# A change to a kernel

A Trainium2 kernel in raw Bass. Each change is traced through the code before it is run; then its result is given, and at the end why.

## The inputs

From the reference program:

~~~python
kernel_name = 'mk_xattn_ffn_d1_seqx_r4_1e96a1'
~~~

The reference program's inputs, by name, type and shape:

~~~text
x: float32 [4, 512, 256]
ctx_1024: float32 [4, 512, 256]
L0_xattn_Wq: float32 [256, 256]
L0_xattn_Wk: float32 [256, 256]
L0_xattn_Wv: float32 [256, 256]
L0_ffn_router_w: float32 [256, 64]
L0_ffn_router_b: float32 [64]
L0_ffn_w1: float32 [64, 256, 64]
L0_ffn_b1: float32 [64, 64]
L0_ffn_w2: float32 [64, 64, 256]
L0_ffn_b2: float32 [64, 256]
L0_ffn_sw1: float32 [2, 256, 512]
L0_ffn_sb1: float32 [2, 512]
L0_ffn_sw2: float32 [2, 512, 256]
L0_ffn_sb2: float32 [2, 256]
~~~

## The kernel

This version passes the check below. Parts that the changes do not touch are left out, as marked.

~~~python
from contextlib import ExitStack
import numpy as np
import concourse.bass as bass
from concourse import mybir
F32 = mybir.dt.float32
F32R = mybir.dt.float32r
ALU = mybir.AluOpType
ACT = mybir.ActivationFunctionType
AX_X = mybir.AxisListType.X
P = 128
GAMMA, THETA, SCALE_BASE, EPS = 0.96875, 10000.0, 512.0, 1e-5
TOP = 8
def build(nc, x, ctxT, wqkv, router_w, router_b, w_ffn, b1T, b2, sb2T, ident, table_q, table_k, decay, out):
    _, BT, D = x.shape
    B, _, KT, L = ctxT.shape
    E = router_w.shape[2]
    CHUNKS = w_ffn.shape[0]
    TURNS = CHUNKS // 2
    ROUTED = E // 2
    H = P // 2
    LT = L // P
    T = B * L
    HALF = T // 2
    BLK = 512
    NBLK = HALF // BLK
    HT = HALF // P
    assert 2 * E == P and D == 256 and KT == 2 and L == BLK and NBLK == 2 and BT == B * LT
    cw_dram = nc.dram_tensor("cw_by_expert", [E, T], F32, kind="Internal").ap()
    with ExitStack() as st:
        def sb(name, shape, dt=F32):
            return st.enter_context(nc.sbuf_tensor(name, shape, dt))
        def sem(name):
            return st.enter_context(nc.semaphore(name))
        ps = [st.enter_context(nc.psum_tensor(f"ps{i}", [P, 2, BLK], F32)) for i in range(4)]
        x_sb = sb("x_sb", [P, BT, D])
        xn_hi = sb("xn_hi", [P, KT, T], F32R)
        xn_lo = sb("xn_lo", [P, KT, T], F32R)
        id_sb = sb("id_sb", [P, P])
        cT = sb("cT", [P, 2, KT, L])
        tabq_sb = sb("tabq_sb", [P, 2, L])
        tabk_sb = sb("tabk_sb", [P, 2, L])
# ... lines 42 to 49 left out
        xn2 = sb("xn2", [P, LT, D])
# ... lines 51 to 56 left out
        rot_q = [outT[:, i, :].rearrange("p (s l) -> p s l", l=L) for i in range(2)]
        rot_k = [cwb[:, i, :].rearrange("p (s l) -> p s l", l=L) for i in range(2)]
        v = sb("v", [P, LT, D])
        SOFF = [sum(L - P * j for j in range(m)) for m in range(LT + 1)]
# ... lines 61 to 66 left out
        rstd = sb("rstd", [P, 2, LT])
        shift = sb("shift", [P, 2, LT])
# ... lines 69 to 98 left out
        s_ident, s_tabq, s_tabk, s_decay = sem("s_ident"), sem("s_tabq"), sem("s_tabk"), sem("s_decay")
        s_w = [sem(f"s_win{i}") for i in range(3)]
        s_rw, s_rb, s_small = sem("s_rw"), sem("s_rb"), sem("s_small")
        s_x = [sem(f"s_xin{b}") for b in range(B)]
        s_ctx = [sem(f"s_ctxin{b}") for b in range(B)]
        s_whi, s_wlo, s_rwhi, s_rwlo = sem("s_whi"), sem("s_wlo"), sem("s_rwhi"), sem("s_rwlo")
        s_mh, s_sb2s = sem("s_mh"), sem("s_sb2s")
        s_b2hi, s_b2hilo = sem("s_b2hi"), sem("s_b2hilo")
        s_st1, s_mv1, s_ve1, s_rs1, s_sh1, s_xn = (
            sem("s_st1"), sem("s_mv1"), sem("s_ve1"), sem("s_rs1"), sem("s_sh1"), sem("s_xn"))
        s_pxT, s_xThi, s_xTlo = sem("s_pxT"), sem("s_xThi"), sem("s_xTlo")
        s_cThi, s_cTlo = sem("s_cThi"), sem("s_cTlo")
        s_pq, s_pk, s_pv = sem("s_pq"), sem("s_pk"), sem("s_pv")
        s_rotq, s_rotk, s_q, s_k, s_v = sem("s_rotq"), sem("s_rotk"), sem("s_q"), sem("s_k"), sem("s_v")
        s_ps, s_sc = sem("s_ps"), sem("s_sc")
        s_po, s_x2 = sem("s_po"), sem("s_x2")
        s_st2, s_mv2, s_ve2, s_rs2, s_sh2, s_xn2 = (
            sem("s_st2"), sem("s_mv2"), sem("s_ve2"), sem("s_rs2"), sem("s_sh2"), sem("s_xn2"))
        s_px2T, s_x2Thi, s_x2Tlo = sem("s_px2T"), sem("s_x2Thi"), sem("s_x2Tlo")
        s_lgp = sem("s_lgp")
        s_plg, s_lg, s_lmax, s_lsh, s_ex = sem("s_plg"), sem("s_lg"), sem("s_lmax"), sem("s_lsh"), sem("s_ex")
        s_top, s_rest, s_sel, s_tsum, s_rsum, s_cw = (
            sem("s_top"), sem("s_rest"), sem("s_sel"), sem("s_tsum"), sem("s_rsum"), sem("s_cw"))
        s_pcw, s_cwT, s_cwhi, s_cwlo = sem("s_pcw"), sem("s_cwT"), sem("s_cwhi"), sem("s_cwlo")
        s_cwout = [sem(f"s_cwout{b}") for b in range(B)]
# ... lines 124 to 132 left out
        def f32(ap):
            return ap.bitcast(F32)
        def three(pe, dst, l_hi, l_lo, r_hi, r_lo, first, last):
            pe.matmul(dst, l_hi, r_lo, start=first, stop=False)
            pe.matmul(dst, l_lo, r_hi, start=False, stop=False)
            return pe.matmul(dst, l_hi, r_hi, start=False, stop=last)
        def score_ps(m):
            n = L - m * P
            return ps[0][:, m, 0:n] if m < 2 else ps[1][:, 0, (m - 2) * 2 * P:(m - 2) * 2 * P + n]
# ... lines 142 to 150 left out
        @block.sync
        def _(sp):
            def load_x(b):
                sp.dma_start(x_sb[:, b * LT:(b + 1) * LT, :], x[:, b * LT:(b + 1) * LT, :]).then_inc(s_x[b], 16)
            def load_w(i):
                sp.dma_start(w_raw[:, i], wqkv[:, i]).then_inc(s_w[i], 16)
            load_w(1)
            sp.dma_start(cT[:, 0], ctxT[0]).then_inc(s_ctx[0], 16)
            load_x(0)
            load_w(2)
            sp.dma_start(id_sb[:], ident).then_inc(s_ident, 16)
            sp.dma_start(tabk_sb[:], table_k).then_inc(s_tabk, 16)
            load_x(1)
            load_w(0)
            sp.dma_start(tabq_sb[:], table_q).then_inc(s_tabq, 16)
            sp.dma_start(cT[:, 1], ctxT[1]).then_inc(s_ctx[1], 16)
            sp.dma_start(decay_sb[:], decay).then_inc(s_decay, 16)
            sp.dma_start(rw_raw[:], router_w).then_inc(s_rw, 16)
            sp.dma_start(rb_sb[:], router_b.partition_broadcast(P)).then_inc(s_rb, 16)
            for i in range(NBLK):
                sp.dma_start(b1_sb[:, i], b1T).then_inc(s_small, 16)
            sp.dma_start(sb2_sb[:], sb2T).then_inc(s_small, 16)
            for i in range(2):
                sp.dma_start(b2_raw[i * E:(i + 1) * E, :], b2).then_inc(s_small, 16)
            for b in range(2, B):
                load_x(b)
                sp.wait_ge(s_cTlo, b - 1)
                sp.dma_start(cT[:, b % 2], ctxT[b]).then_inc(s_ctx[b], 16)
            def load_w1(c, slot):
                sp.dma_start(w1_raw[:, slot], w_ffn[bass.ds(c, 1), :, 0:KT * P]
                             .rearrange("o p (k h) -> p (o k) h", k=KT)).then_inc(s_w1in[slot], 16)
            def step(half, i, first, shared):
                for slot in range(2):
                    c = i * 2 + slot
                    g = c + half * CHUNKS
                    ahead = (c + 1) % CHUNKS if isinstance(c, int) else c + 1
                    if not (half and isinstance(c, int) and c == CHUNKS - 1):
                        if not (half == 0 and first and slot == 0):
                            sp.wait_ge(s_w1lo, g)
                        load_w1(ahead, 1 - slot)
                    if not (first and half == 0):
                        sp.wait_ge(s_w2lo, g - 1)
                    sp.dma_start(w2_raw[:, slot], w_ffn[bass.ds(c, 1), :, KT * P:]
                                 .rearrange("o p n -> p (o n)")).then_inc(s_w2in[slot], 16)
                    if shared:
                        continue
                    if first and slot == 0:
                        for b in range(half * NBLK, (half + 1) * NBLK):
                            sp.wait_ge(s_cwout[b], 16)
                        if half == 0:
                            sp.wait_ge(s_k, B)
                    if not (first and half == 0):
                        sp.wait_ge(s_hcw, NBLK * (c + half * ROUTED - 1))
                    for e in range(2):
                        sp.dma_start(cwb[e * H:(e + 1) * H, slot, :],
                                     cw_dram[bass.ds(c * 2 + e, 1), half * HALF:(half + 1) * HALF]
                                     .broadcast_to([H, HALF])).then_inc(s_cwb[slot], 16)
# ... lines 208 to 210 left out
            for n in range(NBLK, 2 * NBLK):
                sp.wait_ge(s_y, n + 1)
                rows = slice(n * LT, (n + 1) * LT)
                sp.dma_start(out[:, rows], x_sb[:, rows]).then_inc(s_store[1], 16)
            sp.wait_ge(s_store[1], 16 * NBLK)
        @block.tensor
        def _(pe):
            def transpose_x(b, dst):
                pe.wait_ge(s_xn, b + 1)
                for k in range(KT):
                    for t in range(LT):
                        last = pe.transpose(dst[:, k, t * P:(t + 1) * P], xn[:, t, k * P:(k + 1) * P], id_sb[:])
                last.then_inc(s_pxT, 1)
            def project(which, dst, src_hi, src_lo, done):
                for par in range(2):
                    for k in range(KT):
                        cols = slice(par * P, (par + 1) * P)
                        last = three(pe, dst[:, par, :], w_hi[:, which, k, cols], w_lo[:, which, k, cols],
                                     src_hi[:, k, :], src_lo[:, k, :], k == 0, k == KT - 1)
                last.then_inc(done, 1)
            def project_q(b):
                pe.wait_ge(s_xTlo, b + 1)
                if b >= 1:
                    pe.wait_ge(s_sc, 2 * b - 1)
                project(0, ps[0], xT_hi, xT_lo, s_pq)
            def project_k(b):
                pe.wait_ge(s_cTlo, b + 1)
                if b >= 1:
                    pe.wait_ge(s_sc, 2 * b)
                project(1, ps[1], cT_hi, cT_lo, s_pk)
            def project_v(b):
                if b >= 1:
                    pe.wait_ge(s_x2, b)
                for t in range(LT):
                    for k in range(KT):
                        rows = slice(t * P, (t + 1) * P)
                        last = three(pe, ps[3][:, t // 2, (t % 2) * D:(t % 2 + 1) * D], cT_hi[:, k, rows],
                                     cT_lo[:, k, rows], w_hi[:, 2, k, :], w_lo[:, 2, k, :], k == 0, k == KT - 1)
                last.then_inc(s_pv, 1)
            def scores(b, pair):
                for m in (2 * pair, 2 * pair + 1):
                    for par in range(2):
                        last = pe.matmul(score_ps(m), k_[:, par, m * P:(m + 1) * P], q[:, par, m * P:L],
                                         start=par == 0, stop=par == 1)
                last.then_inc(s_ps, 1)
            def attend(b):
                pe.wait_ge(s_sc, 2 * b + 2)
                pe.wait_ge(s_v, b + 1)
                for t in range(LT):
                    for m in range(t + 1):
                        at = SOFF[m] + (t - m) * P
                        last = pe.matmul(ps[3][:, t // 2, (t % 2) * D:(t % 2 + 1) * D], sc[:, at:at + P],
                                         v[:, m, :], start=m == 0, stop=m == t)
                last.then_inc(s_po, 1)
            def transpose_x2(b):
                pe.wait_ge(s_xn2, b + 1)
                if b >= 1:
                    pe.wait_ge(s_lg, b)
                if b == B - 2:
                    pe.wait_ge(s_cwlo, 1)
                for k in range(KT):
                    for t in range(LT):
                        last = pe.transpose(ps[2][:, k, t * P:(t + 1) * P], xn2[:, t, k * P:(k + 1) * P], id_sb[:])
                last.then_inc(s_px2T, 1)
            def logits(b):
                pe.wait_ge(s_x2Tlo, b + 1)
                if b == 0:
                    pe.wait_ge(s_rwlo, 1)
                for t in range(LT):
                    rows = slice(b * L + t * P, b * L + (t + 1) * P)
                    dst = ps[2][:, 0, t * 2 * E:(t + 1) * 2 * E]
                    for k in range(KT):
                        pe.matmul(dst, xn_hi[:, k, rows], rw[:, k].rearrange("p h e -> p (h e)"),
                                  start=k == 0, stop=False)
                        last = pe.matmul(dst[:, 0:E], xn_lo[:, k, rows], rw[:, k, 0, :],
                                         start=False, stop=k == KT - 1)
                last.then_inc(s_plg, 1)
            def transpose_cw(b, dst):
                pe.wait_ge(s_cw, b + 1)
                for t in range(LT):
                    last = pe.transpose(dst[:, t * P:(t + 1) * P], cw[:, b % 2, t], id_sb[:])
                last.then_inc(s_pcw, 1)
            pe.wait_ge(s_wlo, 1)
            project_k(0)
            pe.wait_ge(s_ident, 16)
            transpose_x(0, ps[2])
            pe.wait_ge(s_wlo, 2)
            project_v(0)
            pe.wait_ge(s_wlo, 3)
            project_q(0)
            pe.wait_ge(s_rotk, 1)
            transpose_x(1, ps[1])
            for b in range(B):
                pe.wait_ge(s_q, b + 1)
                pe.wait_ge(s_k, b + 1)
                scores(b, 0)
                pe.wait_ge(s_xTlo, min(b + 2, B))
                scores(b, 1)
                if b == B - 1:
                    transpose_cw(1, ps[1][:, 1, :])
                if b >= 1:
                    transpose_x2(b - 1)
                if b + 1 < B:
                    project_q(b + 1)
                    project_k(b + 1)
                attend(b)
                if b >= 1:
                    logits(b - 1)
                if b == B - 2:
                    transpose_cw(0, ps[2][:, 1, :])
                if b + 2 < B:
                    pe.wait_ge(s_rotk, b + 2)
                    transpose_x(b + 2, ps[1])
                if b + 1 < B:
                    project_v(b + 1)
            def up(half, slot):
# ... lines 327 to 332 left out
            def down_part(slot, g, k, n, end):
                cols = slice(k * P, (k + 1) * P)
                return three(pe, ps[2 + k][:, n, :], w2_hi[:, slot, cols], w2_lo[:, slot, cols],
                             h_hi[:, slot, n, :], h_lo[:, slot, n, :], False, end)
# ... lines 337 to 345 left out
            def bias(half, k):
                for n in range(NBLK):
                    rows = slice(half * HALF + n * BLK, half * HALF + (n + 1) * BLK)
                    dst, cols = ps[2 + k][:, n, :], slice(k * P, (k + 1) * P)
                    pe.matmul(dst, b2_hilo[:, cols], cw_hi[:, rows], start=True, stop=False)
                    pe.matmul(dst, b2_hilo[0:E, cols], cw_lo[:, rows], start=False, stop=False)
# ... lines 352 to 359 left out
                            last = pe.transpose(ps[1 + n][:, t // 2, (t % 2) * D + k * P:(t % 2) * D + (k + 1) * P],
                                                outT[:, k, at:at + P], id_sb[:])
                    last.then_inc(s_pout, 1)
            def first_down():
                transpose_x2(B - 1)
                pe.wait_ge(s_x2, B)
                pe.wait_ge(s_cwlo, B - 2)
                pe.wait_ge(s_b2hilo, 2)
                bias(0, 1)
                pe.wait_ge(s_w2lo, 1)
                pe.wait_ge(s_hlo, 1)
                down_part(0, 0, 1, 0, False)
                logits(B - 1)
                pe.wait_ge(s_hlo, 2)
                down_part(0, 0, 1, 1, False)
                pe.wait_ge(s_lg, B)
                bias(0, 0)
                for n in range(NBLK):
                    last = down_part(0, 0, 0, n, False)
                last.then_inc(s_down, 1)
            def step(half, i, first, shared):
                for slot in range(2):
                    c = i * 2 + slot
                    g = c + half * CHUNKS
                    pe.wait_ge(s_w1lo, g + 1)
                    if not first:
                        pe.wait_ge(s_silu, NBLK * (g - 1))
                    elif half and slot == 0:
                        pe.wait_ge(s_cwhi, B)
                        pe.wait_ge(s_cwlo, B)
                    elif half:
                        pe.wait_ge(s_y, 1)
                    up(half, slot)
                    if first and slot == 0:
                        if half:
                            output(0)
                        continue
                    if first and half == 0:
                        first_down()
                        continue
                    if first:
                        pe.wait_ge(s_y, 2)
                        for k in range(KT):
                            bias(half, k)
                    elif half == 0 and isinstance(c, int) and c == CHUNKS - 1:
                        pe.wait_ge(s_silu, NBLK * g)
                        for j in range(NBLK):
                            transpose_cw(NBLK + j, ps[0][:, j, :])
                    down(1 - slot, g - 1, False)
# ... lines 409 to 413 left out
        def _(act):
            def w_split(i):
                act.wait_ge(s_w[i], 16)
                act.copy(w_hi[:, i], w_raw[:, i]).then_inc(s_whi, 1)
            def ctx_hi(b):
                act.wait_ge(s_ctx[b], 16)
                if b >= 1:
                    act.wait_ge(s_pv, b)
                act.copy(cT_hi[:], cT[:, b % 2]).then_inc(s_cThi, 1)
            def x_hi(b, src):
                act.wait_ge(s_pxT, b + 1)
                if b >= 1:
                    act.wait_ge(s_pq, b)
                act.copy(xT_hi[:], src[:]).then_inc(s_xThi, 1)
            def normalise(b, which, dst, s_shift, s_used, s_done):
                act.wait_ge(s_shift, b + 1)
                if b >= 1:
                    act.wait_ge(s_used, b)
                for t in range(LT):
                    last = act.activation(dst[:, t, :], x_sb[:, b * LT + t, :], ACT.Identity,
                                          bias=shift[:, which, t:t + 1], scale=rstd[:, which, t:t + 1])
                last.then_inc(s_done, 1)
            def v_copy(b):
                act.wait_ge(s_pv, b + 1)
                if b >= 1:
                    act.wait_ge(s_po, b)
                act.copy(v[:], ps[3][:].rearrange("p a (t d) -> p (a t) d", d=D)).then_inc(s_v, 1)
            def x2_hi(b):
                act.wait_ge(s_px2T, b + 1)
                act.copy(xn_hi[:, :, b * L:(b + 1) * L], ps[2][:]).then_inc(s_x2Thi, 1)
            def exps(b):
                act.wait_ge(s_lsh, b + 1)
                if b >= 2:
                    act.wait_ge(s_sel, b - 1)
                act.activation(ex[:, b % 2], lsh[:, b % 2], ACT.Exp).then_inc(s_ex, 1)
            def cw_copy(b, src):
                act.wait_ge(s_pcw, b + 1)
                if b >= 2:
                    act.wait_ge(s_cwout[b - 2], 16)
                act.copy(cwT[:, b % 2], src[0:E, :]).then_inc(s_cwT, 1)
            def cw_split(b, src):
                act.copy(cw_hi[:, b * L:(b + 1) * L], src).then_inc(s_cwhi, 1)
            def w1_split(slot, load):
                act.wait_ge(s_w1in[slot], load * 16)
                act.copy(w1_hi[:, slot], w1_raw[:, slot]).then_inc(s_w1hi, 1)
            def w2_split(slot, load):
                act.wait_ge(s_w2in[slot], load * 16)
                act.copy(w2_hi[:, slot], w2_raw[:, slot]).then_inc(s_w2hi, 1)
            w_split(1)
            ctx_hi(0)
            w_split(2)
            normalise(0, 0, xn, s_sh1, s_pxT, s_xn)
            w_split(0)
            x_hi(0, ps[2])
            normalise(1, 0, xn, s_sh1, s_pxT, s_xn)
            v_copy(0)
            x_hi(1, ps[1])
            ctx_hi(1)
            act.wait_ge(s_rw, 16)
            act.copy(rw[:, :, 0, :], rw_raw[:]).then_inc(s_rwhi, 1)
            act.wait_ge(s_small, 80)
            act.copy(b2_hi[:], b2_raw[:]).then_inc(s_b2hi, 1)
            act.copy(b2_hilo[0:E], b2_raw[0:E]).then_inc(s_b2hilo, 1)
            for b in range(B):
                if b + 2 < B:
                    normalise(b + 2, 0, xn, s_sh1, s_pxT, s_xn)
                if b == B - 1:
                    cw_copy(1, ps[1][:, 1, :])
                    cw_split(1, ps[1][:, 1, :])
                if b >= 1:
                    x2_hi(b - 1)
                if b + 2 < B:
                    x_hi(b + 2, ps[1])
                if b == B - 2:
                    cw_copy(0, ps[2][:, 1, :])
                    cw_split(0, ps[2][:, 1, :])
                if 1 <= b < B - 1:
                    exps(b - 1)
                if b + 1 < B:
                    v_copy(b + 1)
                if b + 2 < B:
                    ctx_hi(b + 2)
                if b == B - 1:
                    act.preload_act_table(ACT.Silu)
                normalise(b, 1, xn2, s_sh2, s_px2T, s_xn2)
                if b == 1:
                    w1_split(0, 1)
                    w1_split(1, 1)
                    w2_split(0, 1)
            def step(half, i, first, shared):
                for slot in range(2):
                    c = i * 2 + slot
                    g = c + half * CHUNKS
                    turn = i + half * TURNS
                    end = half and isinstance(c, int) and i == TURNS - 1
                    for n in range(NBLK):
                        act.wait_ge(s_up, NBLK * g + n + 1)
                        if first and half == 0:
                            act.wait_ge(s_ps, 2 * B)
                        else:
                            act.wait_ge(s_hlo, NBLK * (g - 2) + n + 1)
                        act.activation(h[:, slot, n], ps[slot][:, n, :], ACT.Silu,
                                       bias=b1_sb[:, n, bass.ds(c, 1)]).then_inc(s_silu, 1)
                    if not end:
                        w1_split(slot, turn + 2)
                    if half == 0 and isinstance(c, int) and c == CHUNKS - 1:
                        for j in range(NBLK):
                            cw_copy(NBLK + j, ps[0][:, j, :])
                    for n in range(NBLK):
                        if shared:
                            act.wait_ge(s_silu, NBLK * g + n + 1)
                        else:
                            act.wait_ge(s_hcw, NBLK * (c + half * ROUTED) + n + 1)
                        if not (first and half == 0):
                            act.wait_ge(s_down, g - 1)
                        act.copy(h_hi[:, slot, n], h[:, slot, n]).then_inc(s_hhi, 1)
                    if not (end and slot):
                        if not (first and half == 0 and slot == 0):
                            act.wait_ge(s_down, g)
                        w2_split(1 - slot, turn + 1 + slot)
                    if first and half == 0 and slot == 0:
                        x2_hi(B - 1)
                    if half == 0 and isinstance(i, int) and i == ROUTED // 2 and slot == 0:
                        for b in range(NBLK, B):
                            exps(b)
                        act.preload_act_table(ACT.Silu)
# ... lines 540 to 555 left out
        def _(dve):
            def stats_of(b, which, s_st, s_mv, s_ve, s_shift):
                if b >= 1:
                    dve.wait_ge(s_shift, b)
                for t in range(LT):
                    dve.bn_stats(stats[:, which, t, :], x_sb[:, b * LT + t, :]).then_inc(s_st, 1)
                dve.wait_ge(s_st, LT * (b + 1))
                for t in range(LT):
                    dve.bn_aggr(mv[:, which, t, :], stats[:, which, t, :]).then_inc(s_mv, 1)
                dve.wait_ge(s_mv, LT * (b + 1))
                dve.tensor_scalar(neg_mean[:, which, :], mv[:, which, :, 0], -1.0, None, ALU.mult)
                dve.tensor_scalar(veps[:, which, :], mv[:, which, :, 1], EPS, None, ALU.add).then_inc(s_ve, 1)
            rows_1 = (0, s_st1, s_mv1, s_ve1, s_sh1)
            rows_2 = (1, s_st2, s_mv2, s_ve2, s_sh2)
            def w_rest(i, count):
                dve.wait_ge(s_whi, count)
                dve.tensor_tensor(w_lo[:, i], w_raw[:, i], f32(w_hi[:, i]), ALU.subtract).then_inc(s_wlo, 1)
            def x_lo(b, src):
                dve.wait_ge(s_xThi, b + 1)
                dve.tensor_tensor(xT_lo[:], src[:], f32(xT_hi[:]), ALU.subtract).then_inc(s_xTlo, 1)
            def rotate(b, src, table, rot, s_src, s_used, s_done):
                dve.wait_ge(s_src, b + 1)
                if b >= 1:
                    dve.wait_ge(s_used, b)
                for par in range(2):
                    last = dve.tensor_tensor(rot[par], src[:, par:par + 1, :].broadcast_to([P, 2, L]), table[:],
                                             ALU.mult)
                last.then_inc(s_done, 1)
            def decayed(b, pair):
                dve.wait_ge(s_ps, 2 * b + pair + 1)
                if b >= 1:
                    dve.wait_ge(s_po, b)
                for m in (2 * pair, 2 * pair + 1):
                    last = dve.tensor_tensor(sc[:, SOFF[m]:SOFF[m + 1]], score_ps(m), decay_sb[:, 0:L - m * P], ALU.mult)
                last.then_inc(s_sc, 1)
            def x2_lo(b):
                dve.wait_ge(s_x2Thi, b + 1)
                cols = slice(b * L, (b + 1) * L)
                dve.tensor_tensor(xn_lo[:, :, cols], ps[2][:], f32(xn_hi[:, :, cols]), ALU.subtract).then_inc(s_x2Tlo, 1)
            def route_1(b):
                dve.wait_ge(s_plg, b + 1)
                parts = ps[2][:, 0, :].rearrange("p (t h e) -> p t h e", h=2, e=E)
                dve.tensor_tensor(lg_part[:], parts[:, :, 0, :], rb_sb[:].unsqueeze(1).broadcast_to([P, LT, E]),
                                  ALU.add).then_inc(s_lgp, 1)
                dve.wait_ge(s_lgp, b + 1)
                dve.tensor_tensor(lg[:], parts[:, :, 1, :], lg_part[:], ALU.add).then_inc(s_lg, 1)
                dve.wait_ge(s_lg, b + 1)
                dve.tensor_reduce(lmax[:], lg[:], AX_X, ALU.max).then_inc(s_lmax, 1)
                dve.wait_ge(s_lmax, b + 1)
                dve.tensor_tensor(lsh[:, b % 2], lg[:], lmax[:].unsqueeze(2).broadcast_to([P, LT, E]),
                                  ALU.subtract).then_inc(s_lsh, 1)
            def route_2(b):
                dve.wait_ge(s_ex, b + 1)
                for t in range(LT):
                    dve.max(top[:, t, :], ex[:, b % 2, t, :]).then_inc(s_top, 1)
                dve.wait_ge(s_top, LT * (b + 1))
                for t in range(LT):
                    dve.match_replace(rest[:, t, :], top[:, t, :], ex[:, b % 2, t, :], 0.0).then_inc(s_rest, 1)
                dve.tensor_reduce(tsum[:], top[:], AX_X, ALU.add).then_inc(s_tsum, 1)
                dve.wait_ge(s_rest, LT * (b + 1))
                dve.tensor_tensor(sel[:], ex[:, b % 2], rest[:], ALU.subtract).then_inc(s_sel, 1)
                dve.wait_ge(s_tsum, b + 1)
                dve.reciprocal(rsum[:], tsum[:]).then_inc(s_rsum, 1)
                dve.wait_ge(s_sel, b + 1)
                dve.wait_ge(s_rsum, b + 1)
                if b >= 2:
                    dve.wait_ge(s_pcw, b - 1)
                for i in range(2):
                    last = dve.tensor_tensor(cw[:, b % 2, :, i * E:(i + 1) * E], sel[:],
                                             rsum[:].unsqueeze(2).broadcast_to([P, LT, E]), ALU.mult)
                last.then_inc(s_cw, 1)
            def cw_rest(b, src):
                dve.wait_ge(s_cwhi, b + 1)
                cols = slice(b * L, (b + 1) * L)
                dve.tensor_tensor(cw_lo[:, cols], src[0:E, :], f32(cw_hi[0:E, cols]), ALU.subtract).then_inc(s_cwlo, 1)
            def attended(b):
                dve.wait_ge(s_po, b + 1)
                rows = x_sb[:, b * LT:(b + 1) * LT, :]
                dve.tensor_tensor(rows, ps[3][:].rearrange("p a (t d) -> p (a t) d", d=D), rows, ALU.add).then_inc(s_x2, 1)
            def attended_stats(b):
                dve.wait_ge(s_x2, b + 1)
                stats_of(b, *rows_2)
            def combine_q(b):
                dve.wait_ge(s_rotq, b + 1)
                if b >= 1:
                    dve.wait_ge(s_ps, 2 * b)
                dve.tensor_tensor(q[:, 0, :], rot_q[0][:, 0, :], rot_q[1][:, 1, :], ALU.subtract)
                dve.tensor_tensor(q[:, 1, :], rot_q[0][:, 1, :], rot_q[1][:, 0, :], ALU.add).then_inc(s_q, 1)
            def w1_rest(slot, count):
                dve.wait_ge(s_w1hi, count)
                dve.tensor_tensor(w1_lo[:, slot], w1_raw[:, slot], f32(w1_hi[:, slot]), ALU.subtract).then_inc(s_w1lo, 1)
            def w2_rest(slot, count):
                dve.wait_ge(s_w2hi, count)
                dve.tensor_tensor(w2_lo[:, slot], w2_raw[:, slot], f32(w2_hi[:, slot]), ALU.subtract).then_inc(s_w2lo, 1)
            w_rest(1, 1)
            dve.wait_ge(s_cThi, 1)
            dve.tensor_tensor(cT_lo[:], cT[:, 0], f32(cT_hi[:]), ALU.subtract).then_inc(s_cTlo, 1)
            dve.wait_ge(s_x[0], 16)
            stats_of(0, *rows_1)
            w_rest(2, 2)
            dve.wait_ge(s_tabk, 16)
            dve.wait_ge(s_x[1], 16)
            stats_of(1, *rows_1)
            rotate(0, ps[1], tabk_sb, rot_k, s_pk, s_k, s_rotk)
            w_rest(0, 3)
            x_lo(0, ps[2])
            dve.wait_ge(s_tabq, 16)
            rotate(0, ps[0], tabq_sb, rot_q, s_pq, s_q, s_rotq)
            combine_q(0)
            x_lo(1, ps[1])
            dve.wait_ge(s_rwhi, 1)
            dve.tensor_tensor(rw[:, :, 1, :], rw_raw[:], f32(rw[:, :, 0, :]), ALU.subtract).then_inc(s_rwlo, 1)
            dve.wait_ge(s_small, 80)
            dve.tensor_tensor(sb2s[:], sb2_sb[:, 0, :], sb2_sb[:, 1, :], ALU.add).then_inc(s_sb2s, 1)
            dve.wait_ge(s_b2hi, 1)
            dve.tensor_tensor(b2_hilo[E:2 * E], b2_raw[E:2 * E], f32(b2_hi[E:2 * E]), ALU.subtract).then_inc(s_b2hilo, 1)
            dve.wait_ge(s_decay, 16)
            dve.wait_ge(s_rb, 16)
            for b in range(B):
                if b + 2 < B:
                    dve.wait_ge(s_x[b + 2], 16)
                    stats_of(b + 2, *rows_1)
                decayed(b, 0)
                decayed(b, 1)
                if b == B - 1:
                    cw_rest(1, ps[1][:, 1, :])
                if b >= 1:
                    x2_lo(b - 1)
                if b == B - 2:
                    route_2(0)
                if b + 1 < B:
                    rotate(b + 1, ps[0], tabq_sb, rot_q, s_pq, s_q, s_rotq)
                    combine_q(b + 1)
                    rotate(b + 1, ps[1], tabk_sb, rot_k, s_pk, s_k, s_rotk)
                attended(b)
                if b == B - 1:
                    attended_stats(b)
                if b >= 1:
                    route_1(b - 1)
                if b == B - 2:
                    cw_rest(0, ps[2][:, 1, :])
                if b + 2 < B:
                    x_lo(b + 2, ps[1])
                if b < B - 1:
                    attended_stats(b)
                if b == B - 2:
                    route_2(1)
                if b == B - 2:
                    w1_rest(0, 1)
                    w1_rest(1, 2)
                    w2_rest(0, 1)
            def to_rows(half, n):
                dve.wait_ge(s_pout, NBLK * half + n + 1)
                at = (half * NBLK + n) * LT
                rows = x_sb[:, at:at + LT, :]
                dve.tensor_tensor(rows, ps[1 + n][:].rearrange("p a (t d) -> p (a t) d", d=D), rows,
                                  ALU.add).then_inc(s_y, 1)
            def step(half, i, first, shared):
                for slot in range(2):
                    c = i * 2 + slot
                    g = c + half * CHUNKS
                    end = half and isinstance(c, int) and i == TURNS - 1
                    if not shared:
                        turn = i + half * (ROUTED // 2)
                        dve.wait_ge(s_cwb[slot], turn * 32 + 32)
                        for n in range(NBLK):
                            dve.wait_ge(s_silu, NBLK * g + n + 1)
                            dve.tensor_tensor(h[:, slot, n], h[:, slot, n], cwb[:, slot, n * BLK:(n + 1) * BLK],
                                              ALU.mult).then_inc(s_hcw, 1)
                            if first and half and slot == 0:
                                to_rows(0, n)
                    if not end:
                        w1_rest(slot, g + 3)
                    if first and half == 0 and slot:
                        route_1(B - 1)
                    for n in range(NBLK):
                        dve.wait_ge(s_hhi, NBLK * g + n + 1)
                        dve.tensor_tensor(h_lo[:, slot, n], h[:, slot, n], f32(h_hi[:, slot, n]),
                                          ALU.subtract).then_inc(s_hlo, 1)
                    if not (end and slot):
                        w2_rest(1 - slot, g + 2)
                    if first and half == 0 and slot == 0:
                        x2_lo(B - 1)
                    if half == 0 and isinstance(i, int) and i == ROUTED // 2:
                        route_2(NBLK + slot)
            for half in range(2):
                over_chunks(dve, half, step)
                if half == 0:
                    for j in range(NBLK):
# ... lines 745 to 747 left out
                for n in range(NBLK):
# ... lines 749 to 752 left out
                    dve.tensor_scalar(outT[:, 1, n * BLK:(n + 1) * BLK], ps[3][:, n, :], sb2s[:, 1:2], None,
                                      ALU.add).then_inc(s_outT[1], 1)
            for n in range(NBLK):
                to_rows(1, n)
        @block.gpsimd
        def _(pool):
            pool.memset(minus_half[:], -0.5).then_inc(s_mh, 1)
            pool.wait_ge(s_mh, 1)
            def scale_shift(b, which, s_ve, s_used, s_rs, s_shift):
                pool.wait_ge(s_ve, b + 1)
                if b >= 1:
                    pool.wait_ge(s_used, b)
                pool.tensor_tensor(rstd[:, which, :], veps[:, which, :], minus_half[:], ALU.pow).then_inc(s_rs, 1)
                pool.wait_ge(s_rs, b + 1)
                pool.tensor_tensor(shift[:, which, :], neg_mean[:, which, :], rstd[:, which, :],
                                   ALU.mult).then_inc(s_shift, 1)
            rows_1 = (0, s_ve1, s_xn, s_rs1, s_sh1)
            rows_2 = (1, s_ve2, s_xn2, s_rs2, s_sh2)
            def combine_k(b):
                pool.wait_ge(s_rotk, b + 1)
                if b >= 1:
                    pool.wait_ge(s_ps, 2 * b)
                pool.tensor_tensor(k_[:, 0, :], rot_k[0][:, 0, :], rot_k[1][:, 1, :], ALU.subtract)
                pool.tensor_tensor(k_[:, 1, :], rot_k[0][:, 1, :], rot_k[1][:, 0, :], ALU.add).then_inc(s_k, 1)
            def ctx_lo(b):
                pool.wait_ge(s_cThi, b + 1)
                pool.tensor_tensor(cT_lo[:], cT[:, b % 2], f32(cT_hi[:]), ALU.subtract).then_inc(s_cTlo, 1)
            def cw_store(b):
                pool.wait_ge(s_cwT, b + 1)
                pool.dma_start(cw_dram[:, b * L:(b + 1) * L], cwT[:, b % 2]).then_inc(s_cwout[b], 16)
            scale_shift(0, *rows_1)
            scale_shift(1, *rows_1)
            combine_k(0)
            ctx_lo(1)
            for b in range(B):
                if b + 2 < B:
                    scale_shift(b + 2, *rows_1)
                if b == B - 1:
                    cw_store(1)
                if b + 1 < B:
                    combine_k(b + 1)
                if b == B - 2:
                    cw_store(0)
                scale_shift(b, *rows_2)
                if b + 2 < B:
                    ctx_lo(b + 2)
            cw_store(B - 2)
            cw_store(B - 1)
            for n in range(NBLK):
                pool.wait_ge(s_y, n + 1)
                rows = slice(n * LT, (n + 1) * LT)
                pool.dma_start(out[:, rows], x_sb[:, rows]).then_inc(s_store[0], 16)
            pool.wait_ge(s_store[0], 16 * NBLK)
def shape_constants(L, D):
    f = np.float32
    half = D // 2
# ... lines 809 to 815 left out
    rot_q = np.stack([(cos * scale).T, (sin * scale).T], axis=1)
    rot_k = np.stack([(cos * inverse).T, (sin * inverse).T], axis=1)
# ... lines 818 to 821 left out
def laid_out(inputs):
    a = {k: np.asarray(v) for k, v in inputs.items()}
    x, ctx = a["x"], a["ctx_1024"]
    B, L, D = x.shape
    KT, LT = D // P, L // P
    E, _, H = a["L0_ffn_w1"].shape
    ES, _, HS = a["L0_ffn_sw1"].shape
    PAIR, CS = P // H, HS // P
    def rows_by_kt(w):
        return w.reshape(KT, P, w.shape[1]).transpose(1, 0, 2)
    def even_odd(w):
        return np.concatenate([w[:, 0::2], w[:, 1::2]], axis=1)
# ... lines 834 to 850 left out
_NAMES = ["x", "ctxT", "wqkv", "router_w", "router_b", "w_ffn", "b1T", "b2", "sb2T",
          "ident", "rot_q", "rot_k", "decay"]
def kernel(**inputs):
    import concourse.bacc as bacc
    from concourse.bass_utils import run_bass_kernel_spmd
    B, L, D = inputs["x"].shape
# ... lines 857 to 860 left out
    for name in _NAMES:
        a = np.ascontiguousarray(laid[name])
        arrays[f"in_{name}"] = a
        args.append(nc.dram_tensor(f"in_{name}", a.shape, mybir.dt.from_np(a.dtype), kind="ExternalInput").ap())
    out = nc.dram_tensor("out_rows", (P, B * L // P, D), F32, kind="ExternalOutput").ap()
# ... lines 866 to 869 left out
~~~

## The check

Each version is built for the chip and then run in the instruction-level simulator with its race detector on. The run must end, and the outputs must be finite and agree with the reference within bounds. A version can fail by a data race, a semaphore race, a deadlock, NaN or inf, wrong values, a read of memory that it has not written, or a refusal by the build. The simulator fills memory that was never written with NaN and refuses most reads of bytes that still belong to an earlier tile.

## Change 1, to the kernel above

~~~diff
--- before.py
+++ after.py
@@ -109,11 +109,13 @@
         s_pxT, s_xThi, s_xTlo = sem("s_pxT"), sem("s_xThi"), sem("s_xTlo")
         s_cThi, s_cTlo = sem("s_cThi"), sem("s_cTlo")
         s_pq, s_pk, s_pv = sem("s_pq"), sem("s_pk"), sem("s_pv")
-        s_rotq, s_rotk, s_q, s_k, s_v = sem("s_rotq"), sem("s_rotk"), sem("s_q"), sem("s_k"), sem("s_v")
+        s_rotq, s_rotk, s_k, s_v = sem("s_rotq"), sem("s_rotk"), sem("s_k"), sem("s_v")
+        s_q0, s_q = sem("s_q0"), sem("s_q")
         s_ps, s_sc = sem("s_ps"), sem("s_sc")
         s_po, s_x2 = sem("s_po"), sem("s_x2")
         s_st2, s_mv2, s_ve2, s_rs2, s_sh2, s_xn2 = (
             sem("s_st2"), sem("s_mv2"), sem("s_ve2"), sem("s_rs2"), sem("s_sh2"), sem("s_xn2"))
+        s_xn2_last = sem("s_xn2_last")
         s_px2T, s_x2Thi, s_x2Tlo = sem("s_px2T"), sem("s_x2Thi"), sem("s_x2Tlo")
         s_lgp = sem("s_lgp")
         s_plg, s_lg, s_lmax, s_lsh, s_ex = sem("s_plg"), sem("s_lg"), sem("s_lmax"), sem("s_lsh"), sem("s_ex")
@@ -154,15 +156,15 @@
                 sp.dma_start(x_sb[:, b * LT:(b + 1) * LT, :], x[:, b * LT:(b + 1) * LT, :]).then_inc(s_x[b], 16)
             def load_w(i):
                 sp.dma_start(w_raw[:, i], wqkv[:, i]).then_inc(s_w[i], 16)
+            load_x(0)
             load_w(1)
             sp.dma_start(cT[:, 0], ctxT[0]).then_inc(s_ctx[0], 16)
-            load_x(0)
+            load_w(0)
+            sp.dma_start(id_sb[:], ident).then_inc(s_ident, 16)
             load_w(2)
-            sp.dma_start(id_sb[:], ident).then_inc(s_ident, 16)
             sp.dma_start(tabk_sb[:], table_k).then_inc(s_tabk, 16)
+            sp.dma_start(tabq_sb[:], table_q).then_inc(s_tabq, 16)
             load_x(1)
-            load_w(0)
-            sp.dma_start(tabq_sb[:], table_q).then_inc(s_tabq, 16)
             sp.dma_start(cT[:, 1], ctxT[1]).then_inc(s_ctx[1], 16)
             sp.dma_start(decay_sb[:], decay).then_inc(s_decay, 16)
             sp.dma_start(rw_raw[:], router_w).then_inc(s_rw, 16)
@@ -263,11 +265,14 @@
                                          v[:, m, :], start=m == 0, stop=m == t)
                 last.then_inc(s_po, 1)
             def transpose_x2(b):
-                pe.wait_ge(s_xn2, b + 1)
+                if b < B - 1:
+                    pe.wait_ge(s_xn2, b + 1)
+                else:
+                    pe.wait_ge(s_xn2_last, 1)
                 if b >= 1:
                     pe.wait_ge(s_lg, b)
-                if b == B - 2:
-                    pe.wait_ge(s_cwlo, 1)
+                if b >= 2:
+                    pe.wait_ge(s_cwlo, b - 1)
                 for k in range(KT):
                     for t in range(LT):
                         last = pe.transpose(ps[2][:, k, t * P:(t + 1) * P], xn2[:, t, k * P:(k + 1) * P], id_sb[:])
@@ -290,34 +295,37 @@
                 for t in range(LT):
                     last = pe.transpose(dst[:, t * P:(t + 1) * P], cw[:, b % 2, t], id_sb[:])
                 last.then_inc(s_pcw, 1)
+            pe.wait_ge(s_ident, 16)
+            transpose_x(0, ps[2])
             pe.wait_ge(s_wlo, 1)
             project_k(0)
-            pe.wait_ge(s_ident, 16)
-            transpose_x(0, ps[2])
             pe.wait_ge(s_wlo, 2)
+            project_q(0)
+            pe.wait_ge(s_wlo, 3)
             project_v(0)
-            pe.wait_ge(s_wlo, 3)
-            project_q(0)
             pe.wait_ge(s_rotk, 1)
             transpose_x(1, ps[1])
             for b in range(B):
-                pe.wait_ge(s_q, b + 1)
+                if b == 0:
+                    pe.wait_ge(s_q0, 1)
+                else:
+                    pe.wait_ge(s_q, b)
                 pe.wait_ge(s_k, b + 1)
                 scores(b, 0)
                 pe.wait_ge(s_xTlo, min(b + 2, B))
                 scores(b, 1)
-                if b == B - 1:
-                    transpose_cw(1, ps[1][:, 1, :])
+                if b + 1 < B:
+                    project_q(b + 1)
                 if b >= 1:
                     transpose_x2(b - 1)
                 if b + 1 < B:
-                    project_q(b + 1)
                     project_k(b + 1)
                 attend(b)
+                if b >= 2:
+                    pe.wait_ge(s_x2Tlo, b)
+                    transpose_cw(b - 2, ps[2][:, 1, :])
                 if b >= 1:
                     logits(b - 1)
-                if b == B - 2:
-                    transpose_cw(0, ps[2][:, 1, :])
                 if b + 2 < B:
                     pe.wait_ge(s_rotk, b + 2)
                     transpose_x(b + 2, ps[1])
@@ -363,7 +371,6 @@
             def first_down():
                 transpose_x2(B - 1)
                 pe.wait_ge(s_x2, B)
-                pe.wait_ge(s_cwlo, B - 2)
                 pe.wait_ge(s_b2hilo, 2)
                 bias(0, 1)
                 pe.wait_ge(s_w2lo, 1)
@@ -461,9 +468,9 @@
                 act.copy(w2_hi[:, slot], w2_raw[:, slot]).then_inc(s_w2hi, 1)
             w_split(1)
             ctx_hi(0)
-            w_split(2)
             normalise(0, 0, xn, s_sh1, s_pxT, s_xn)
             w_split(0)
+            w_split(2)
             x_hi(0, ps[2])
             normalise(1, 0, xn, s_sh1, s_pxT, s_xn)
             v_copy(0)
@@ -477,16 +484,13 @@
             for b in range(B):
                 if b + 2 < B:
                     normalise(b + 2, 0, xn, s_sh1, s_pxT, s_xn)
-                if b == B - 1:
-                    cw_copy(1, ps[1][:, 1, :])
-                    cw_split(1, ps[1][:, 1, :])
                 if b >= 1:
                     x2_hi(b - 1)
+                if b >= 2:
+                    cw_copy(b - 2, ps[2][:, 1, :])
+                    cw_split(b - 2, ps[2][:, 1, :])
                 if b + 2 < B:
                     x_hi(b + 2, ps[1])
-                if b == B - 2:
-                    cw_copy(0, ps[2][:, 1, :])
-                    cw_split(0, ps[2][:, 1, :])
                 if 1 <= b < B - 1:
                     exps(b - 1)
                 if b + 1 < B:
@@ -495,7 +499,8 @@
                     ctx_hi(b + 2)
                 if b == B - 1:
                     act.preload_act_table(ACT.Silu)
-                normalise(b, 1, xn2, s_sh2, s_px2T, s_xn2)
+                if b < B - 1:
+                    normalise(b, 1, xn2, s_sh2, s_px2T, s_xn2)
                 if b == 1:
                     w1_split(0, 1)
                     w1_split(1, 1)
@@ -576,7 +581,10 @@
             def rotate(b, src, table, rot, s_src, s_used, s_done):
                 dve.wait_ge(s_src, b + 1)
                 if b >= 1:
-                    dve.wait_ge(s_used, b)
+                    if s_used is s_k:
+                        dve.wait_ge(s_k, b)
+                    elif b >= 2:
+                        dve.wait_ge(s_q, b - 1)
                 for par in range(2):
                     last = dve.tensor_tensor(rot[par], src[:, par:par + 1, :].broadcast_to([P, 2, L]), table[:],
                                              ALU.mult)
@@ -592,13 +600,14 @@
                 dve.wait_ge(s_x2Thi, b + 1)
                 cols = slice(b * L, (b + 1) * L)
                 dve.tensor_tensor(xn_lo[:, :, cols], ps[2][:], f32(xn_hi[:, :, cols]), ALU.subtract).then_inc(s_x2Tlo, 1)
-            def route_1(b):
+            def route_0(b):
                 dve.wait_ge(s_plg, b + 1)
                 parts = ps[2][:, 0, :].rearrange("p (t h e) -> p t h e", h=2, e=E)
                 dve.tensor_tensor(lg_part[:], parts[:, :, 0, :], rb_sb[:].unsqueeze(1).broadcast_to([P, LT, E]),
                                   ALU.add).then_inc(s_lgp, 1)
                 dve.wait_ge(s_lgp, b + 1)
                 dve.tensor_tensor(lg[:], parts[:, :, 1, :], lg_part[:], ALU.add).then_inc(s_lg, 1)
+            def route_1(b):
                 dve.wait_ge(s_lg, b + 1)
                 dve.tensor_reduce(lmax[:], lg[:], AX_X, ALU.max).then_inc(s_lmax, 1)
                 dve.wait_ge(s_lmax, b + 1)
@@ -635,33 +644,38 @@
             def attended_stats(b):
                 dve.wait_ge(s_x2, b + 1)
                 stats_of(b, *rows_2)
-            def combine_q(b):
-                dve.wait_ge(s_rotq, b + 1)
-                if b >= 1:
-                    dve.wait_ge(s_ps, 2 * b)
+            def combine_q0():
+                dve.wait_ge(s_rotq, 1)
                 dve.tensor_tensor(q[:, 0, :], rot_q[0][:, 0, :], rot_q[1][:, 1, :], ALU.subtract)
-                dve.tensor_tensor(q[:, 1, :], rot_q[0][:, 1, :], rot_q[1][:, 0, :], ALU.add).then_inc(s_q, 1)
+                dve.tensor_tensor(q[:, 1, :], rot_q[0][:, 1, :], rot_q[1][:, 0, :], ALU.add).then_inc(s_q0, 1)
+            def normalise_last():
+                dve.wait_ge(s_sh2, B)
+                dve.wait_ge(s_px2T, B - 1)
+                for t in range(LT):
+                    last = dve.tensor_scalar(xn2[:, t, :], x_sb[:, (B - 1) * LT + t, :], rstd[:, 1, t:t + 1],
+                                             shift[:, 1, t:t + 1], ALU.mult, ALU.add)
+                last.then_inc(s_xn2_last, 1)
             def w1_rest(slot, count):
                 dve.wait_ge(s_w1hi, count)
                 dve.tensor_tensor(w1_lo[:, slot], w1_raw[:, slot], f32(w1_hi[:, slot]), ALU.subtract).then_inc(s_w1lo, 1)
             def w2_rest(slot, count):
                 dve.wait_ge(s_w2hi, count)
                 dve.tensor_tensor(w2_lo[:, slot], w2_raw[:, slot], f32(w2_hi[:, slot]), ALU.subtract).then_inc(s_w2lo, 1)
+            dve.wait_ge(s_x[0], 16)
+            stats_of(0, *rows_1)
             w_rest(1, 1)
             dve.wait_ge(s_cThi, 1)
             dve.tensor_tensor(cT_lo[:], cT[:, 0], f32(cT_hi[:]), ALU.subtract).then_inc(s_cTlo, 1)
-            dve.wait_ge(s_x[0], 16)
-            stats_of(0, *rows_1)
-            w_rest(2, 2)
-            dve.wait_ge(s_tabk, 16)
+            w_rest(0, 2)
+            w_rest(2, 3)
+            x_lo(0, ps[2])
             dve.wait_ge(s_x[1], 16)
             stats_of(1, *rows_1)
+            dve.wait_ge(s_tabk, 16)
             rotate(0, ps[1], tabk_sb, rot_k, s_pk, s_k, s_rotk)
-            w_rest(0, 3)
-            x_lo(0, ps[2])
             dve.wait_ge(s_tabq, 16)
             rotate(0, ps[0], tabq_sb, rot_q, s_pq, s_q, s_rotq)
-            combine_q(0)
+            combine_q0()
             x_lo(1, ps[1])
             dve.wait_ge(s_rwhi, 1)
             dve.tensor_tensor(rw[:, :, 1, :], rw_raw[:], f32(rw[:, :, 0, :]), ALU.subtract).then_inc(s_rwlo, 1)
@@ -677,33 +691,33 @@
                     stats_of(b + 2, *rows_1)
                 decayed(b, 0)
                 decayed(b, 1)
-                if b == B - 1:
-                    cw_rest(1, ps[1][:, 1, :])
-                if b >= 1:
-                    x2_lo(b - 1)
-                if b == B - 2:
-                    route_2(0)
+                if b >= 2:
+                    route_2(b - 2)
                 if b + 1 < B:
                     rotate(b + 1, ps[0], tabq_sb, rot_q, s_pq, s_q, s_rotq)
-                    combine_q(b + 1)
+                if b >= 1:
+                    x2_lo(b - 1)
+                if b + 1 < B:
                     rotate(b + 1, ps[1], tabk_sb, rot_k, s_pk, s_k, s_rotk)
+                if b == 1:
+                    w1_rest(0, 1)
+                    w1_rest(1, 2)
+                    w2_rest(0, 1)
                 attended(b)
                 if b == B - 1:
                     attended_stats(b)
-                if b >= 1:
-                    route_1(b - 1)
-                if b == B - 2:
-                    cw_rest(0, ps[2][:, 1, :])
-                if b + 2 < B:
-                    x_lo(b + 2, ps[1])
+                if b >= 2:
+                    cw_rest(b - 2, ps[2][:, 1, :])
+                if b >= 1:
+                    route_0(b - 1)
                 if b < B - 1:
+                    if b >= 1:
+                        route_1(b - 1)
+                    if b + 2 < B:
+                        x_lo(b + 2, ps[1])
                     attended_stats(b)
-                if b == B - 2:
-                    route_2(1)
-                if b == B - 2:
-                    w1_rest(0, 1)
-                    w1_rest(1, 2)
-                    w2_rest(0, 1)
+            normalise_last()
+            route_1(B - 2)
             def to_rows(half, n):
                 dve.wait_ge(s_pout, NBLK * half + n + 1)
                 at = (half * NBLK + n) * LT
@@ -727,15 +741,16 @@
                     if not end:
                         w1_rest(slot, g + 3)
                     if first and half == 0 and slot:
+                        route_0(B - 1)
                         route_1(B - 1)
                     for n in range(NBLK):
                         dve.wait_ge(s_hhi, NBLK * g + n + 1)
                         dve.tensor_tensor(h_lo[:, slot, n], h[:, slot, n], f32(h_hi[:, slot, n]),
                                           ALU.subtract).then_inc(s_hlo, 1)
+                        if first and half == 0 and slot == 0 and n == 0:
+                            x2_lo(B - 1)
                     if not (end and slot):
                         w2_rest(1 - slot, g + 2)
-                    if first and half == 0 and slot == 0:
-                        x2_lo(B - 1)
                     if half == 0 and isinstance(i, int) and i == ROUTED // 2:
                         route_2(NBLK + slot)
             for half in range(2):
@@ -768,6 +783,11 @@
                                    ALU.mult).then_inc(s_shift, 1)
             rows_1 = (0, s_ve1, s_xn, s_rs1, s_sh1)
             rows_2 = (1, s_ve2, s_xn2, s_rs2, s_sh2)
+            def combine_q(b):
+                pool.wait_ge(s_rotq, b + 1)
+                pool.wait_ge(s_ps, 2 * b)
+                pool.tensor_tensor(q[:, 0, :], rot_q[0][:, 0, :], rot_q[1][:, 1, :], ALU.subtract)
+                pool.tensor_tensor(q[:, 1, :], rot_q[0][:, 1, :], rot_q[1][:, 0, :], ALU.add).then_inc(s_q, 1)
             def combine_k(b):
                 pool.wait_ge(s_rotk, b + 1)
                 if b >= 1:
@@ -787,12 +807,11 @@
             for b in range(B):
                 if b + 2 < B:
                     scale_shift(b + 2, *rows_1)
-                if b == B - 1:
-                    cw_store(1)
                 if b + 1 < B:
+                    combine_q(b + 1)
                     combine_k(b + 1)
-                if b == B - 2:
-                    cw_store(0)
+                if b >= 2:
+                    cw_store(b - 2)
                 scale_shift(b, *rows_2)
                 if b + 2 < B:
                     ctx_lo(b + 2)
~~~

### Trace

1. The hunks in order.
 - Semaphores: `s_q` loses its first increment to the new `s_q0`; `s_xn2_last` is new.
 - SP: `load_x(0)` first, weights in order 1, 0, 2, tables earlier.
 - PE `transpose_x2`: the last batch waits on `s_xn2_last`; `s_cwlo >= b - 1` from b = 2 (ps[2]).
 - PE prologue: transpose_x(0), k, q, v. Loop: `project_q(b + 1)` ahead of `transpose_x2`; `transpose_cw(b - 2, ps[2][:, 1, :])` before logits.
 - `first_down`: drops `s_cwlo >= B - 2`.
 - ACT: w_split order 1, 0, 2; cw_copy and cw_split of b - 2 from ps[2] bank 1; no normalise(3) into xn2. The `w1_split` block under `if b == 1` stays at the end of the iteration.
 - DVE: rotate's WAR wait changes for q; route_1 splits into route_0 and route_1; combine_q0; normalise_last; prologue reordered; the loop reordered, with `w1_rest(0, 1)`, `w1_rest(1, 2)`, `w2_rest(0, 1)` moved to b == 1 ahead of `attended(b)`. In the step, x2_lo(B-1) moves to n == 0.
 - Pool: combine_q(b) for b >= 1; `cw_store(b - 2)`.

2. Sizes. L = 512, NBLK = 2, so HALF = 1024, T = 2048 and B = 4; LT = 4. The batch loops run b = 0 to 3. No buffer grows; two semaphores are added.

3. Weight order in the prologue. ACT splits 1, 0, 2, so s_whi = 1, 2, 3; DVE has `w_rest(1, 1)`, `w_rest(0, 2)`, `w_rest(2, 3)`; PE waits s_wlo 1 for k, 2 for q, 3 for v. All three agree.

4. Can the prologue stall? DVE stats_of(0) needs only s_x[0]. Pool gives s_sh1 = 1, ACT normalise(0) gives s_xn = 1, PE transposes into ps[2] and gives s_pxT = 1, and x_hi(0) gives s_xThi = 1. x_lo(0) then gives s_xTlo = 1, project_q(0) gives s_pq = 1, and project_v(0) follows at s_wlo = 3. rotate(0) of k gives s_rotk = 1, which frees ps[1] for transpose_x(1). That transpose also needs s_xn = 2: stats_of(1) precedes the rotate on DVE and needs s_x[1] and s_sh1 >= 1. The prologue drains, with x_lo(1) taking s_xTlo to 2.

5. Does x_hi(1) overwrite xT_hi while project_q(0) reads it? x_hi(1) waits `s_pq >= 1`, and x_lo(1) comes behind s_xThi = 2, so xT_lo is covered as well.

6. The q split at b = 0. rotate(1, ps[0]) writes rot_q with no direct wait for combine_q0. DVE has by then passed `s_ps >= 1` in decayed(0, 0), and PE issued those scores after `s_q0 >= 1`; that closes the WAR. Pool combine_q(1) waits s_rotq >= 2 and s_ps >= 2, so scores(0) have finished reading q. For b = 2 rotate waits s_q >= 1, which is combine_q(1). The two pool subtract/add instructions write different halves, and each Q7 core takes its share in order, so the second one's completion over all eight cores covers the first. Legal engine and memory: rot_q and q are SBUF.

7. Iteration b = 0. PE: scores(0), project_q(1), project_k(1), attend(0), transpose_x(2, ps[1]) after s_rotk >= 2, project_v(1) after s_x2 >= 1. DVE: attended(0) gives s_x2 = 1, x_lo(2) gives s_xTlo = 3, attended_stats(0) gives s_ve2 = 1. ACT ends with normalise(0, 1, xn2), giving s_xn2 = 1. Pool gives s_q = 1, s_k = 2, s_sh2 = 1 and ctx_lo(2). Every wait is met.

8. Iteration b = 1 on DVE, in program order: stats_of(3), decayed(1, 0), decayed(1, 1), rotate(2) of q, x2_lo(0), rotate(2) of k, then `w1_rest(0, 1)`. The last opens with `dve.wait_ge(s_w1hi, count)`, count 1. Who raises s_w1hi? Only `w1_split`, whose first call on ACT is under `if b == 1:` at the end of ACT's iteration 1.

9. ACT's iteration 1 before that call: normalise(3), x2_hi(0), x_hi(3), exps(0), v_copy(2), ctx_hi(3), normalise(1, 1, xn2).
 - x2_hi(0) passes: transpose_x2(0) has s_xn2 = 1.
 - x_hi(3) waits s_pxT >= 4; PE reaches transpose_x(3) after attend(1), logits(0) and s_rotk >= 3, all available.
 - exps(0) opens with `act.wait_ge(s_lsh, b + 1)`, so s_lsh >= 1. s_lsh is raised only in route_1, and `route_1(b - 1)` with b = 1 is route_1(0), placed in DVE's iteration 1 after `attended(b)`, hence after `w1_rest(0, 1)`.

10. Is the cycle real? DVE stands at w1_rest(0, 1) for s_w1hi >= 1; ACT stands at exps(0) for s_lsh >= 1; each producer is behind the other's wait. The skill's page on PSUM calls the ScalarE and VectorE queues strict FIFO, so neither engine steps past its wait. The guard `1 <= b < B - 1` is true for b = 1, so exps(0) is not skipped.

11. Would ACT pass by any other route? Even without exps(0), v_copy(2) needs s_pv >= 3, project_v(2) needs s_x2 >= 2, and that is attended(1), again behind w1_rest. normalise(1, 1) needs s_sh2 >= 2, hence stats of attended_stats(1), also behind it. Three chains close the same cycle. In the version before the change, w1_rest stood at the end of b == B - 2 = 2, after ACT's iteration 1 could end.

12. Remaining places, briefly. PE comes to rest in project_v(2) on s_x2 >= 2, and Pool in scale_shift(1, rows_2) on s_ve2 >= 2. The new uses of ps[2] bank 1, normalise_last, `s_xn2_last` and the moved x2_lo(B-1) all lie after the stop. For the record, transpose_cw(0) waits s_x2Tlo >= 2, so x2_lo(1) has left the bank, and transpose_x2(2) waits s_cwlo >= 1 before reusing it. up and over_chunks are partly left out, and nothing in them runs before the stop, since they follow the batch loop.

13. Weighing. The accesses ahead of the stop are ordered (steps 5 to 7), so no race is expected to be met earlier. The DVE–ACT cycle at b = 1 does not depend on timing: it holds on every schedule. The forecast is a deadlock, with DVE at s_w1hi and ACT at s_lsh.

Verdict before the run: it deadlocks (chance of passing: 2 in 100).

### Result

The version deadlocked.

~~~text
DeadlockException: Deadlock detected!
simulate(): machine quiescent with 50 timeline(s) still parked — deadlock:
  core 0 I-1690: parked on SemWait { wait: SyncWait { sync_type: semaphore, id: 164, ant_name: Some("s_lsh"), wait_mode: sem_ge_imm, wait_value: Some(1), wait_reg: None }, receive_overhead_ns: 8 }
  core 0 I-2508: parked on SemWait { wait: SyncWait { sync_type: semaphore, id: 186, ant_name: Some("s_w1hi"), wait_mode: sem_ge_imm, wait_value: Some(1), wait_reg: None }, receive_overhead_ns: 7 }
  core 0 I-3109: parked on SemWait { wait: SyncWait { sync_type: semaphore, id: 152, ant_name: Some("s_ve2"), wait_mode: sem_ge_imm, wait_value: Some(2), wait_reg: None }, receive_overhead_ns: 8 }
[cut]
~~~

## Trying a fix

Steps 8 to 10 found it: s_lsh at 1 is ACT in exps(0), s_w1hi at 1 is DVE in `w1_rest(0, 1)`, s_ve2 at 2 is Pool behind them; the message is then cut. A repair must place the block after attended_stats(1); iteration B - 2 keeps it before `attended(b)`.

~~~diff
--- before.py
+++ after.py
@@ -700,5 +700,5 @@
                 if b + 1 < B:
                     rotate(b + 1, ps[1], tabk_sb, rot_k, s_pk, s_k, s_rotk)
-                if b == 1:
+                if b == B - 2:
                     w1_rest(0, 1)
                     w1_rest(1, 2)
~~~

With B = 4 the block runs in DVE's iteration 2. By then route_1(0), attended(1) and attended_stats(1) have been issued, so ACT can finish exps(0), v_copy(2) and normalise(1, 1, xn2) and raise s_w1hi. The counts 1 and 2 are unchanged. The printed waits of iterations 2 and 3 and of first_down also appear to resolve; an alias in the left-out buffer lines is the main risk. A pass is expected. Chance of passing: 88 in 100.

The patched version passed the check.

The run confirms the cure in the simulator; a chip was not tried. The patch gives up the move into iteration 1 but keeps the block ahead of `attended(b)`. "A repair must place the block after attended_stats(1)" is too strong: by the printed waits, moving ACT's three splits ahead of `exps(b - 1)` would break the cycle too. The forecast's alias risk was a guess at left-out lines; the pass shows no fault there.

## Why change 1 failed

The rule comes from the code together with the Trainium skill's PSUM page: ScalarE and VectorE queues are strict FIFO, so neither engine can step past a wait whose producer stands behind the other's. Before change 1 the block stood at the end of `b == B - 2`, after ACT could finish iteration 1. By that rule a chip would hang as well (not run).

The trace in hindsight. The forecast was right; steps 8 to 10 decided it. Step 1 is false on a detail without bearing on the verdict: of SP's tables only `tabq_sb` moves up, from ninth to eighth load, while `tabk_sb` moves from sixth to seventh.

Step 11's further chains hold by the code. Step 12 says that nothing in `over_chunks` runs before the stop. That does not fit SP, which has no batch loop of compute: its printed loads wait there for `s_cTlo` up to 2, met before the stop, so its first chunk loads likely start earlier (SP's call of its `step` is in left-out lines). Step 12's PE stop in `project_v(2)` is not among the printed lines of the message. The trace named no second fault, and the patched version's run showed none.

To carry over. When a consumer's wait is moved earlier on an in-order engine, list what stands ahead of its producer on the other engine, and check whether any wait there can be met only after an instruction that now follows the moved one, be it directly or through waits on further engines.
